# A change to a kernel

A Trainium2 kernel in Tile. Each change is traced through the code before it is run; then its result is given, and at the end why.

## The inputs

From the reference program:

~~~python
kernel_name = 'mk_gnn_preln_d2_gnn_r32_2545f6'
~~~

The reference program's inputs, by name, type and shape:

~~~text
x: float32 [3125, 64]
src: int32 [103125]
dst: int32 [103125]
edge_weight: float32 [103125]
node_vec: float32 [3125]
L0_gnn_w11: float32 [64, 64]
L0_gnn_b11: float32 [64]
L0_gnn_w12: float32 [64, 64]
L0_gnn_b12: float32 [64]
L0_gnn_w21: float32 [64, 128]
L0_gnn_b21: float32 [128]
L0_gnn_w22: float32 [128, 64]
L0_gnn_b22: float32 [64]
L0_gnn_w31: float32 [64, 64]
L0_gnn_b31: float32 [64]
L0_gnn_w32: float32 [64, 64]
L0_gnn_b32: float32 [64]
L1_gnn_init_w: float32 [64, 128]
L1_gnn_init_b: float32 [128]
L1_gnn_te_w1: float32 [128, 128]
L1_gnn_te_b1: float32 [128]
L1_gnn_te_w2: float32 [128, 128]
L1_gnn_te_b2: float32 [128]
L1_gnn_gat_w0: float32 [128, 256]
L1_gnn_att_src0: float32 [8, 32]
L1_gnn_att_dst0: float32 [8, 32]
L1_gnn_gat_b0: float32 [256]
L1_gnn_adj_w0: float32 [128, 256]
L1_gnn_adj_b0: float32 [256]
L1_gnn_bn_g0: float32 [256]
L1_gnn_bn_b0: float32 [256]
L1_gnn_gat_w1: float32 [256, 256]
L1_gnn_att_src1: float32 [8, 32]
L1_gnn_att_dst1: float32 [8, 32]
L1_gnn_gat_b1: float32 [256]
L1_gnn_adj_w1: float32 [256, 256]
L1_gnn_adj_b1: float32 [256]
L1_gnn_bn_g1: float32 [256]
L1_gnn_bn_b1: float32 [256]
L1_gnn_gat_w2: float32 [256, 128]
L1_gnn_att_src2: float32 [8, 16]
L1_gnn_att_dst2: float32 [8, 16]
L1_gnn_gat_b2: float32 [128]
L1_gnn_adj_w2: float32 [256, 128]
L1_gnn_adj_b2: float32 [128]
L1_gnn_bn_g2: float32 [128]
L1_gnn_bn_b2: float32 [128]
L1_gnn_out_w: float32 [128, 64]
L1_gnn_out_b: float32 [64]
~~~

## The kernel

This version passes the check below. Parts that the changes do not touch are left out, as marked.

~~~python
from contextlib import ExitStack
import math
import numpy as np
import concourse.bass as bass
import concourse.tile as tile
from concourse import mybir
from concourse._compat import with_exitstack
F32 = mybir.dt.float32
BF16 = mybir.dt.bfloat16
I32 = mybir.dt.int32
AF = mybir.ActivationFunctionType
ALU = mybir.AluOpType
AX = mybir.AxisListType
PSUM = bass.MemoryType.PSUM
ENG = mybir.EngineType
P = 128
N = 3125
E = 103125
NT = 25
Q = 125
NP = NT * P
D0 = 64
H = 8
LD = 128
GC = 4
GE = GC * P
J = 806
NG = (E + NT * (GE - 1)) // GE
NSLOT = NG * GE
BLK = 512
# ... lines 31 to 33 left out
GAP = 60.0
NEG = -1e30
CAPS = (64, 44, 42, 40, 39, 38, 37, 36, 36, 35, 34, 34, 33, 33, 32, 31, 31, 30, 30, 29, 28, 27, 26, 25, 23)
CMAX = max(CAPS)
# ... lines 38 to 44 stand in the diff
def blocks():
    return [(c, min(BLK, NP - c)) for c in range(0, NP, BLK)]
# ... lines 47 to 52 stand in the diff
        nc, c = self.nc, self.consts
        self.diff = c.tile([P, P], I32, name="diff")
        nc.gpsimd.iota(self.diff, pattern=[[1, P]], base=0, channel_multiplier=-1)
        self.ident = c.tile([P, P], F32, name="ident")
        nc.vector.tensor_scalar(self.ident, self.diff, 0.0, None, op0=ALU.is_equal)
        self.after = c.tile([P, P], F32, name="after")
        nc.vector.tensor_scalar(self.after, self.diff, 0.0, None, op0=ALU.is_gt)
        self.ones = c.tile([P, P], F32, name="ones")
        nc.vector.memset(self.ones, 1.0)
        self.iota = c.tile([P, P], F32, name="iota")
        nc.gpsimd.iota(self.iota, pattern=[[1, P]], base=0, channel_multiplier=0, allow_small_or_imprecise_dtypes=True)
# ... lines 64 to 76 left out
    def row(self, pool, name):
        ap = self.ins[name]
        if len(ap.shape) == 2:
            ap = ap.rearrange("a b -> (a b)")
        t = pool.tile([P, ap.shape[0]], F32, name=name)
# ... lines 82 to 98 stand in the diff
        nc.vector.tensor_mul(sq, self.h, self.h)
        nc.vector.reduce_sum(v, sq, axis=AX.X)
        nc.vector.tensor_scalar(v, v, 1.0 / D0, LN_EPS, op0=ALU.mult, op1=ALU.add)
        nc.scalar.activation(v, v, AF.Sqrt)
        nc.vector.reciprocal(v, v)
# ... lines 104 to 124 stand in the diff
            nc.vector.tensor_scalar(o, o, 0.0, None, op0=ALU.max)
    def embed(self, pool, io, xt):
        nc, ps = self.nc, self.ps
        w1, w2 = self.weight(pool, "L1_gnn_te_w1")[:, 0], self.weight(pool, "L1_gnn_te_w2")[:, 0]
        b1, b2, b0 = (self.column(pool, f"L1_gnn_{n}") for n in ("te_b1", "te_b2", "init_b"))
# ... lines 130 to 137 left out
        for c0, w in blocks():
# ... lines 139 to 151 left out
            p1 = ps.tile([P, BLK], F32, name="p1", tag="mm")
            nc.tensor.matmul(p1[:, :w], w1, k, start=True, stop=True)
            s = io.tile([P, BLK], F32, name="em_s")[:, :w]
            nc.scalar.activation(s, p1[:, :w], AF.Sigmoid, bias=b1)
            nc.vector.scalar_tensor_tensor(s, p1[:, :w], b1, s, op0=ALU.add, op1=ALU.mult)
            p2 = ps.tile([P, BLK], F32, name="p2", tag="mm")
# ... lines 158 to 171 stand in the diff
    def lrelu(self, out, z):
        self.nc.vector.scalar_tensor_tensor(out, z, SLOPE, z, op0=ALU.mult, op1=ALU.max)
    def project(self, pool, io, layer, K, D, xt, xw, als, ald):
        nc, ps = self.nc, self.ps
# ... lines 176 to 179 left out
        S = 5
        for t0 in range(0, NT, S):
# ... lines 182 to 195 left out
    def close(self, pool, io, layer, K, D, xt, yt, parts, spare):
        nc, ps = self.nc, self.ps
# ... lines 198 to 203 left out
        for c0, w in blocks():
# ... lines 205 to 218 left out
        for ko in range(KO):
            y = yt[ko]
            st = pool.tile([P, 4], F32, name="st", bufs=2)
            sq = spare.rearrange("p t w -> p (t w)")[:, :N]
# ... lines 223 to 230 left out
            for c0, w in blocks():
                v = y[:, c0 : c0 + w]
                s = io.tile([P, BLK], F32, name="bn_s", bufs=2)[:, :w]
                nc.vector.tensor_scalar(v, v, st[:, 3:4], bb[:, ko : ko + 1], op0=ALU.mult, op1=ALU.add)
                nc.scalar.activation(s, v, AF.Sigmoid)
# ... lines 236 to 256 stand in the diff
        c = ctx.enter_context(self.tc.tile_pool(name="general", bufs=1))
        self.ps = ctx.enter_context(self.tc.tile_pool(name="ps", bufs=2, space=PSUM))
        self.src = c.tile([P, NG * GC], I32, name="src")
        self.rec = c.tile([P, NG * GC, 4], F32, name="rec")
        self.bins = c.tile([1, NG], I32, name="bins")
        self.table = self.tc.dram_tile([NP, D0], F32, name="table")
    def order_edges(self):
        nc, tc, ps = self.nc, self.tc, self.ps
        rec_d = tc.dram_tile([NSLOT + P, 4], F32, name="rec_d")
        with tc.tile_pool(name="order", bufs=1) as sp:
            nc.gpsimd.memset(self.rec, 0.0)
            nc.gpsimd.memset(self.rec[:, :, 1], -1.0)
            flat = self.rec.rearrange("p s f -> p (s f)")
# ... lines 270 to 288 left out
            run = sp.tile([P, 1 + NT * J], F32, name="run")
# ... lines 290 to 303 left out
            pp = ps.tile([P, 2, NT], F32, name="pp", tag="mm")
# ... lines 305 to 315 left out
            base = sp.tile([P, NT], F32, name="base")
# ... lines 317 to 354 left out
    def gather(self, out, table, column, idx=None):
        idx = self.src if idx is None else idx
# ... lines 357 to 366 left out
        nc, ps, L = self.nc, self.ps, f"L0_gnn_%s{layer}%d"
        w1, w2 = self.weight(pool, L % ("w", 1))[:, 0], self.weight(pool, L % ("w", 2))[:, 0]
        b1, b2 = self.column(pool, L % ("b", 1)), self.row(pool, L % ("b", 2))
        F = w1.shape[1]
        acc = pool.tile([D0, NT, P], F32, name="gin_acc", bufs=2)
        for t in range(NT):
            pt = ps.tile([D0, P], F32, name="pt", tag="tr")
# ... lines 374 to 378 left out
            pa = ps.tile([D0, P], F32, name="pa", tag="agg")
# ... lines 380 to 388 left out
        for c0, w in blocks():
# ... lines 390 to 395 left out
        nc, tc, ps = self.nc, self.tc, self.ps
# ... lines 397 to 428 left out
    def gat(self, pool, io, layer, K, D, xt, yt):
        nc, tc, ps = self.nc, self.tc, self.ps
        C, W, S = D // H, D + H, 5
        acc = pool.tile([P, NT, W], F32, name="acc")
# ... lines 433 to 437 left out
        for t0, t1 in self.project(pool, io, layer, K, D, xt, acc, als, ald):
# ... lines 439 to 441 left out
        pt = ps.tile([P, P], F32, name="pt", tag="tr")
# ... lines 443 to 445 left out
        pt = ps.tile([P, H], F32, name="pt", tag="tr")
        nc.tensor.transpose(pt, m1.to_broadcast([H, P]), self.ident[:H, :H])
        nc.vector.tensor_copy(m8, pt)
        own = pool.tile([P, NT, H], F32, name="own")
# ... lines 450 to 456 left out
        nc.vector.reduce_max(far, z, axis=AX.XY)
        pt = ps.tile([1, P], F32, name="pt", tag="tr")
        nc.tensor.transpose(pt, far, self.ident)
        nc.vector.reduce_max(far[:1], pt, axis=AX.X)
        flag = pool.tile([1, 1], I32, name="flag")
# ... lines 462 to 469 left out
        nc.vector.tensor_scalar(own, own, 0.0, None, op0=ALU.min)
        nc.scalar.activation(own, own, AF.Exp)
        for t0 in range(0, NT, S):
# ... lines 473 to 475 left out
        for g in range(NG):
            rows = io.tile([P, GC, W], F32, name="rows", bufs=4)
            for c in range(GC):
                self.gather(rows[:, c], tab, g * GC + c)
            to = io.tile([P, GC, P], F32, name="to", bufs=3)
# ... lines 481 to 500 left out
            pa = ps.tile([P, W], F32, name="pa", tag="agg")
# ... lines 502 to 509 left out
        nc.vector.reciprocal(own, als)
        def parts(t0, n):
            a = acc[:, t0 : t0 + n, :D].rearrange("p t (h c) -> p t h c", c=C)
            nc.vector.tensor_tensor(a, a, own[:, t0 : t0 + n, :, None].to_broadcast([P, n, H, C]), op=ALU.mult)
            return [acc[:, t0 : t0 + n, :D]]
        self.close(pool, io, layer, K, D, xt, yt, parts, acc)
# ... lines 516 to 530 stand in the diff
            def load(name, dt, fill):
                t, ap = sp.tile([P, J], dt, name=f"in_{name}"), self.ins[name]
                nc.vector.memset(t, fill)
                for a, b in ((0, 112), (112, 127)):
# ... lines 535 to 542 stand in the diff
            rows_d = tc.dram_tile([P, J], F32, name="dst_rows")
            nc.sync.dma_start(rows_d, d)
            src, wgt = load("src", I32, 0), load("edge_weight", F32, 0.0)
            both = sp.tile([P, J + 1, 2], F32, name="both")
            nc.gpsimd.tensor_copy(both[:, :J, 0], src)
            nc.gpsimd.tensor_copy(both[:, :J, 1], wgt)
# ... lines 549 to 556 stand in the diff
            nc.vector.reduce_max(bad[:, 0:1], step[:, 1:], axis=AX.X)
            ends = sp.tile([P, 2, P], F32, name="ends")
            for i, j in enumerate((0, J - 1)):
                pt = ps.tile([P, P], F32, name="pt", bufs=2)
                nc.tensor.transpose(pt, d[:, j : j + 1].to_broadcast([P, P]), self.ident)
                nc.vector.tensor_copy(ends[:, i], pt)
            firsts, lasts = ends[:, 0], ends[:, 1]
            over = sp.tile([P, P - 1], F32, name="over")
# ... lines 565 to 568 left out
            under = sp.tile([P, NT, P], F32, name="under")
# ... lines 570 to 572 left out
            row = sp.tile([P, NT], F32, name="row")
# ... lines 574 to 605 left out
    def rank(self, sp, ps, count, caps, bad):
        nc = self.nc
        bins = sp.tile([P, BINS], F32, name="bins")
        nc.gpsimd.iota(bins, pattern=[[-1, BINS]], base=CMAX, channel_multiplier=0, allow_small_or_imprecise_dtypes=True)
        oh = sp.tile([P, BINS, NT], F32, name="oh")
        nc.vector.tensor_tensor(
            oh, bins[:, :, None].to_broadcast([P, BINS, NT]), count[:, None, :].to_broadcast([P, BINS, NT]), op=ALU.is_equal
        )
        flat = oh.rearrange("p d t -> p (d t)")
        ahead = sp.tile([P, BINS * NT], F32, name="ahead")
        tot = sp.tile([P, BINS * NT], F32, name="tot")
        for c0 in range(0, BINS * NT, BLK):
            w = min(BLK, BINS * NT - c0)
            for lhs, o in ((self.after, ahead), (self.ones, tot)):
                pp = ps.tile([P, BLK], F32, name="pp", tag="pp", bufs=2)
                nc.tensor.matmul(pp[:, :w], lhs, flat[:, c0 : c0 + w], start=True, stop=True)
                nc.scalar.copy(o[:, c0 : c0 + w], pp[:, :w])
        run = sp.tile([P, BINS * NT], F32, name="run")
        nc.vector.tensor_tensor_scan(
            run, self.ones[:, :1].to_broadcast([P, BINS * NT]), tot, 0.0, op0=ALU.mult, op1=ALU.add
        )
        most = sp.tile([P, BINS], F32, name="most")
        nc.vector.memset(most, float(NP))
        for t in reversed([t for t in range(NT) if caps[t] < CMAX]):
            nc.vector.memset(most[:, : CMAX - caps[t]], float(t * P))
        upto = run.rearrange("p (d t) -> p d t", t=NT)[:, :, NT - 1]
        nc.vector.tensor_sub(most, upto, most)
        nc.vector.reduce_max(bad, most, axis=AX.X)
        nc.vector.tensor_sub(run, run, tot)
        nc.vector.tensor_add(run, run, ahead)
        nc.vector.tensor_mul(run, run, flat)
        pl = sp.tile([P, NT], F32, name="pl")
        nc.vector.reduce_sum(pl, run.rearrange("p (d t) -> p t d", t=NT), axis=AX.X)
        nc.vector.tensor_copy(self.place, pl)
    def slots(self):
        nc, tc = self.nc, self.tc
# ... lines 642 to 659 stand in the diff
            nodei = sp.tile([P, NT], I32, name="nodei")
            nc.vector.tensor_copy(nodei, node[:, :, 0])
            at = sp.tile([P, NT], I32, name="at")
            nc.vector.tensor_scalar(at, node[:, :, 1], 2.0, None, op0=ALU.mult)
            deg = sp.tile([P, NT], F32, name="deg_at")
# ... lines 665 to 672 stand in the diff
                    out=sw[:, c].rearrange("p k f -> p (k f)"), out_offset=None, in_=one,
# ... lines 674 to 826 stand in the diff
            st = self.nc.gpsimd.indirect_dma_start(
                out=table, out_offset=bass.IndirectOffsetOnAxis(ap=idx, axis=0), in_=row, in_offset=None
            )
            if group:
                self.tc.declare_no_dep(st.ins, group=group, reason="each has a row of its own")
                self.tc.add_to_no_dep_group(group, st.ins)
# ... lines 833 to 836 left out
    def gin(self, pool, io, layer, last, h, out):
        nc, ps, L = self.nc, self.ps, f"L0_gnn_%s{layer}%d"
        ap = self.ins[L % ("w", 1)]
        F = ap.shape[1]
        w1 = pool.tile([2 * D0, F], F32, name=f"gin_w{layer}")
        for i in range(2):
# ... lines 843 to 874 stand in the diff
        name = lambda n: f"L1_gnn_{n}{layer}"
        tab = tc.dram_tile([N + 1, W], F32, name=f"tab{layer}")
        ald_d = tc.dram_tile([NP, H], F32, name=f"ald{layer}")
        dense = tc.dram_tile([KO, P, NP], F32, name=f"gat_dense{layer}")
        res = tc.dram_tile([NP, D], F32, name=f"gat_res{layer}")
        more = tc.dram_tile([NP, D + 2 * H], F32, name=f"gat_more{layer}")
        with ExitStack() as ctx:
# ... lines 882 to 928 left out
            with tc.tile_pool(name=f"gat_sum{layer}", bufs=2) as io, tc.tile_pool(
# ... lines 930 to 932 left out
            with tc.tile_pool(name=f"gat_io{layer}", bufs=2) as io, tc.tile_pool(
                name=f"gat_ps_io{layer}", bufs=3, space=PSUM
            ) as ps:
                self.close_rows(pool, io, ps, D, yt, stat, back, dense, res, more, bg, bb, xt[0])
    def add_edges(self, io, ps, layer, D, xt, yt, xw, ald, stat, tab, ald_d, res, more):
        nc = self.nc
# ... lines 939 to 954 stand in the diff
            last = io.tile([P, 2, W], F32, name="last")[:Q]
            return [(0, HALF, tiles[2 * t % 3]), (HALF, HALF, tiles[(2 * t + 1) % 3]), (2 * HALF, 2, last)]
        def logits(name, n, rows=P):
            a = ps.tile([P, BLK], F32, name=name, tag=name)[:rows]
            half = BLK // 2
            e = a[:, BLK - n * H :] if n * H > half else a[:, half : half + n * H]
# ... lines 961 to 966 left out
        def weigh(t, now):
            l, e = logits("le1", NS, Q)
            wide = [Q, NS, H]
            for s0, n, rows in now:
                nc.vector.tensor_tensor(
                    l[:, s0 : s0 + n], rows[:, :, D:], ald[:, t, None, :].to_broadcast([Q, n, H]), op=ALU.add
                )
            nc.vector.tensor_tensor(l, l, self.void[:Q, t, :, None].to_broadcast(wide), op=ALU.add)
            bend(l, NS)
            self.exps(l, e, stat[:, t])
            return e
# ... lines 978 to 991 left out
            at = io.tile([P, H], F32, name="at", bufs=3)
# ... lines 993 to 995 left out
                rows = io.tile([P, SG, W], F32, name="rows", bufs=MORE[0] // SG + 1)
# ... lines 997 to 1071 left out
        res, more = (a[:N].rearrange("(t p) d -> p t d", p=Q) for a in (res, more))
# ... lines 1073 to 1086 left out
        for b, t0 in enumerate(range(0, NT, 4)):
# ... lines 1088 to 1133 left out
def gats(tc, k, xts):
    tc.nc.vector.memset(xts[0][0][:, N:], 0.0)
    cur, nxt = xts
    for layer, (K, D) in enumerate(GATS):
        with tc.tile_pool(name=f"gat{layer}", bufs=1) as gp, tc.tile_pool(name=f"gat_io{layer}", bufs=2) as io:
            k.gat(gp, io, layer, K, D, cur, nxt)
        cur, nxt = nxt, cur
    with tc.tile_pool(name="end", bufs=1) as gp:
        k.finish(gp, gp, cur[0])
# ... lines 1143 to 1148 stand in the diff
        k.norm_relu(gp)
        k.store_rows(k.table, k.h, 0, NT)
        k.embed(gp, io, xts[0][0])
        for layer in (1, 2, 3):
            k.gin(gp, io, layer, layer == 3)
        k.norm_relu(gp)
        k.add_features(gp, io, xts[0][0])
    gats(tc, k, xts)
@with_exitstack
def fast(ctx: ExitStack, tc: tile.TileContext, k):
# ... lines 1159 to 1171 stand in the diff
                k.gin(gp, io, layer, layer == 3, *h)
                h.reverse()
            k.h = h[0]
            k.norm_relu(gp)
        with tc.tile_pool(name="fadd_ps", bufs=2, space=PSUM) as k.ps:
            k.add_features(gp, gp, cur[0])
    tc.nc.vector.memset(cur[0][:, N:], 0.0)
    for layer, (K, D) in enumerate(GATS):
        k.gat(layer, K, D, cur, nxt)
        cur, nxt = nxt, cur
    with tc.tile_pool(name="end", bufs=1) as gp, tc.tile_pool(name="end_ps", bufs=2, space=PSUM) as k.ps:
        k.finish(gp, gp, cur[0])
# ... lines 1184 to 1190 stand in the diff
    go = tc.nc.values_load(
        k.flag[:1, :1], min_val=0, max_val=1, skip_runtime_bounds_check_because="a comparison's result"
    )
# ... lines 1194 to 1208 left out
    ins = {
        n[3:]: nc.dram_tensor(n, a.shape, mybir.dt.from_np(a.dtype), kind="ExternalInput").ap() for n, a in arrays.items()
    }
# ... lines 1212 to 1216 left out
~~~

## The check

Each version is built for the chip and then run in the instruction-level simulator with its race detector on. The run must end, and the outputs must be finite and agree with the reference within bounds. A version can fail by a data race, a semaphore race, a deadlock, NaN or inf, wrong values, a read of memory that it has not written, or a refusal by the build. The simulator fills memory that was never written with NaN and refuses most reads of bytes that still belong to an earlier tile. Tile gives a tile its slot at its first write; tiles of one tag take their slots in the order in which the code first writes them, while other ready work may be reordered; a deadlock over slots is found when the kernel is built. The race detector takes semaphore waits and drains, with what follows from them, as order. Queue order serves between TensorE's matmuls and transposes, except in the row-tile case below; on another engine it does not order a compute instruction's write after an earlier compute instruction's read, whatever the distance. It also counts as data races, when nothing orders them, two engines on one PSUM bank and 32-partition quadrant, reads included; two matmuls from different row tiles of one tiling mode into one bank and quadrant; and two Pool instructions in which different Q7 cores both read or both write the same 16 partitions, the cores being counted from each operand's start partition. A wait on an engine's compute instruction covers its earlier compute instructions. Most reads of SBUF or PSUM bytes last written under another tensor's name are refused, padding included.

## Change 1, to the kernel above

~~~diff
--- before.py
+++ after.py
@@ -38,7 +38,9 @@
 NC = sum(CAPS)
 BINS = CMAX + 1
 MORE = (44, 24, 22, 21, 20, 19, 18, 17, 17, 16, 16, 15, 15, 14, 14, 13, 13, 13, 12, 11, 11, 10, 10, 8, 7)
+NM = sum(MORE)
 RMAX = 48
+LEFT = [min(RMAX, c - 10) for c in CAPS]
 SHIFT = 10
 SG = 8
 IN_BLOCKS = "a count of block starts, between 1 and 25, less 1"
@@ -47,6 +49,7 @@
 class Base:
     def __init__(self, ctx, tc, ins, out):
         self.tc, self.nc, self.ins, self.out = tc, tc.nc, ins, out
+        self.B = P
         self.consts = ctx.enter_context(tc.tile_pool(name="consts", bufs=1))
         self.constants()
     def constants(self):
@@ -82,17 +85,18 @@
         self.nc.scalar.dma_start(t, ap.partition_broadcast(P))
         return t
     def load_x(self):
-        nc, x = self.nc, self.ins["x"]
-        full = N // P * P
-        nc.vector.memset(self.x[:, NT - 1], 0.0)
-        nc.scalar.dma_start(self.x[:, : NT - 1], x[:full].rearrange("(t p) d -> p t d", p=P))
-        nc.scalar.dma_start(self.x[: N - full, NT - 1], x[full:])
+        nc, x, B = self.nc, self.ins["x"], self.B
+        full = N // B
+        if full < NT:
+            nc.vector.memset(self.x[:, full], 0.0)
+            nc.scalar.dma_start(self.x[: N - full * B, full], x[full * B :])
+        nc.scalar.dma_start(self.x[:, :full], x[: full * B].rearrange("(t p) d -> p t d", p=B))
     def norm_relu(self, pool):
         nc = self.nc
-        wide = [P, NT, D0]
-        m = pool.tile([P, NT], F32, name="ln_m")
-        v = pool.tile([P, NT], F32, name="ln_v")
-        sq = pool.tile(wide, F32, name="ln_sq")
+        wide = [self.B, NT, D0]
+        m = pool.tile([P, NT], F32, name="ln_m")[: self.B]
+        v = pool.tile([P, NT], F32, name="ln_v")[: self.B]
+        sq = pool.tile([P, NT, D0], F32, name="ln_sq")[: self.B]
         nc.vector.reduce_sum(m, self.x, axis=AX.X)
         nc.vector.tensor_scalar(m, m, 1.0 / D0, None, op0=ALU.mult)
         nc.vector.tensor_tensor(self.h, self.x, m[:, :, None].to_broadcast(wide), op=ALU.subtract)
@@ -104,21 +108,22 @@
         nc.vector.tensor_tensor(self.h, self.h, v[:, :, None].to_broadcast(wide), op=ALU.mult)
         nc.vector.tensor_scalar(self.h, self.h, 0.0, None, op0=ALU.max)
     def store_rows(self, table, rows, t0, t1):
-        self.nc.sync.dma_start(table[t0 * P : t1 * P].rearrange("(t p) d -> p t d", p=P), rows[:, t0:t1])
+        B = self.B
+        self.nc.sync.dma_start(table[t0 * B : t1 * B].rearrange("(t p) d -> p t d", p=B), rows[:, t0:t1])
     def mlp(self, io, acc, weights, F, last, t0, out):
-        nc, ps = self.nc, self.ps
+        nc, ps, B = self.nc, self.ps, self.B
         w1, w2, b1, b2 = weights
         w = acc.shape[1]
-        n = w // P
+        n = w // B
         p1 = ps.tile([F, BLK], F32, name="p1", tag="mm")
         nc.tensor.matmul(p1[:, :w], w1, acc, start=True, stop=True)
         h1 = io.tile([F, BLK], F32, name="gin_h1", bufs=2)
         nc.scalar.activation(h1[:, :w], p1[:, :w], AF.Relu, bias=b1)
-        p2 = ps.tile([P, BLK // P, D0], F32, name="p2", tag="mm")
+        p2 = ps.tile([P, BLK // P, D0], F32, name="p2", tag="mm")[:B]
         for i in range(n):
-            nc.tensor.matmul(p2[:, i], h1[:, i * P : (i + 1) * P], w2, start=True, stop=True)
+            nc.tensor.matmul(p2[:, i], h1[:, i * B : (i + 1) * B], w2, start=True, stop=True)
         o = out[:, t0 : t0 + n]
-        nc.vector.tensor_tensor(o, p2[:, :n], b2[:, None, :].to_broadcast([P, n, D0]), op=ALU.add)
+        nc.vector.tensor_tensor(o, p2[:, :n], b2[:B, None, :].to_broadcast([B, n, D0]), op=ALU.add)
         if last:
             nc.vector.tensor_add(self.x[:, t0 : t0 + n], self.x[:, t0 : t0 + n], o)
         else:
@@ -158,14 +163,16 @@
             nc.tensor.matmul(p2[:, :w], w2, s, start=True, stop=True)
             nc.scalar.activation(xt[:, c0 : c0 + w], p2[:, :w], AF.Identity, bias=b20)
     def add_features(self, pool, io, xt):
-        nc, ps = self.nc, self.ps
+        nc, ps, B = self.nc, self.ps, self.B
         w0 = self.weight(pool, "L1_gnn_init_w")[:, 0]
-        for c0, w in blocks():
+        for t0 in range(0, NT, 4):
+            n = min(4, NT - t0)
+            c0, w = t0 * B, n * B
             ht = io.tile([D0, BLK], F32, name="ht")
-            for i in range(w // P):
-                pt = ps.tile([D0, P], F32, name="pt", tag="tr")
-                nc.tensor.transpose(pt, self.h[:, c0 // P + i], self.ident)
-                nc.scalar.copy(ht[:, i * P : (i + 1) * P], pt)
+            for i in range(n):
+                pt = ps.tile([D0, P], F32, name="pt", tag="tr")[:, :B]
+                nc.tensor.transpose(pt, self.h[:, t0 + i], self.ident[:B, :B])
+                nc.scalar.copy(ht[:, i * B : (i + 1) * B], pt)
             p = ps.tile([P, BLK], F32, name="p1", tag="mm")
             nc.tensor.matmul(p[:, :w], w0, ht[:, :w], start=True, stop=True)
             nc.vector.tensor_add(xt[:, c0 : c0 + w], xt[:, c0 : c0 + w], p[:, :w])
@@ -236,21 +243,21 @@
                 nc.vector.tensor_mul(v, v, s)
             nc.vector.memset(y[:, N:], 0.0)
     def finish(self, pool, io, xt):
-        nc, ps = self.nc, self.ps
+        nc, ps, B = self.nc, self.ps, self.B
         w, b = self.weight(pool, "L1_gnn_out_w")[:, 0], self.row(pool, "L1_gnn_out_b")
-        full = N // P
+        full = N // B
         for t0 in range(0, NT, 4):
             n = min(4, NT - t0)
-            p = ps.tile([P, 4, D0], F32, name="p2", tag="mm")
+            p = ps.tile([P, 4, D0], F32, name="p2", tag="mm")[:B]
             for i in range(n):
-                nc.tensor.matmul(p[:, i], xt[:, (t0 + i) * P : (t0 + i + 1) * P], w, start=True, stop=True)
+                nc.tensor.matmul(p[:, i], xt[:, (t0 + i) * B : (t0 + i + 1) * B], w, start=True, stop=True)
             o = self.x[:, t0 : t0 + n]
-            nc.vector.tensor_tensor(o, o, b[:, None, :].to_broadcast([P, n, D0]), op=ALU.add)
+            nc.vector.tensor_tensor(o, o, b[:B, None, :].to_broadcast([B, n, D0]), op=ALU.add)
             nc.vector.tensor_tensor(o, o, p[:, :n], op=ALU.add)
             if t0 + n <= full:
                 self.store_rows(self.out, self.x, t0, t0 + n)
             else:
-                self.nc.sync.dma_start(self.out[full * P :], self.x[: N - full * P, full])
+                self.nc.sync.dma_start(self.out[full * B :], self.x[: N - full * B, full])
 class General(Base):
     def __init__(self, base, ctx):
         self.__dict__.update(base.__dict__)
@@ -516,15 +523,16 @@
 class Fast(Base):
     def __init__(self, base, ctx):
         self.__dict__.update(base.__dict__)
+        self.B, self.x = Q, base.x[:Q]
         self.keep = ctx.enter_context(self.tc.tile_pool(name="keep", bufs=1))
         self.node = self.keep.tile([P, NT, 4], I32, name="node")
         self.place = self.keep.tile([P, NT], I32, name="place")
         self.flag = self.keep.tile([1, 1], I32, name="flag")
-        self.bad = self.keep.tile([P, 8], F32, name="bad")
+        self.bad = self.keep.tile([P, 6], F32, name="bad")
         self.edges = self.tc.dram_tile([P * J + P, 2], F32, name="edges")
-        self.adj = self.tc.dram_tile([NP * NP + NC * P, 1], F32, name="adj")
-        self.hot = self.tc.dram_tile([NT, Q, NP], F32, name="hot")
-        self.adj_rows = self.adj[: NP * NP].rearrange("(s d) f -> s (d f)", d=NP)
+        self.adj = self.tc.dram_tile([N * N + NM * P, 1], F32, name="adj")
+        self.hot = self.tc.dram_tile([NT, Q, N], F32, name="hot")
+        self.adj_rows = self.adj[: N * N].rearrange("(s d) f -> s (d f)", d=N)
     def search(self):
         nc, tc = self.nc, self.tc
         with tc.tile_pool(name="search", bufs=1) as sp, tc.tile_pool(name="search_ps", bufs=1, space=PSUM) as ps:
@@ -535,8 +543,6 @@
                     nc.sync.dma_start(t[a:b], ap[a * J : b * J].rearrange("(p j) -> p j", j=J))
                 nc.sync.dma_start(t[127:128, : E - 127 * J], ap[127 * J :].rearrange("(p j) -> p j", p=1))
                 return t
-            zero = sp.tile([P, NP], F32, name="zero")
-            nc.gpsimd.memset(zero, 0.0)
             dst = load("dst", I32, 1 << 20)
             d = sp.tile([P, J], F32, name="d")
             nc.vector.tensor_copy(d, dst)
@@ -549,8 +555,6 @@
             nc.gpsimd.memset(both[:, J], 0.0)
             nc.scalar.dma_start(self.edges[: P * J].rearrange("(p j) f -> p j f", j=J), both[:, :J])
             nc.scalar.dma_start(self.edges[P * J :], both[:, J])
-            for t in range(NT):
-                nc.scalar.dma_start(self.adj_rows[t * P : (t + 1) * P], zero)
             bad = self.bad
             step = sp.tile([P, J], F32, name="step")
             nc.vector.tensor_sub(step[:, 1:], d[:, : J - 1], d[:, 1:])
@@ -642,18 +646,22 @@
         keep = self.keep
         self.perm = keep.tile([P, NT], I32, name="perm")
         self.idx = keep.tile([P, NT, RMAX], I32, name="idx")
-        self.lane = keep.tile([P, NT, NT], F32, name="lane")
         self.void = keep.tile([P, NT, NT + 1], F32, name="void")
         self.none = keep.tile([1, 256 + H], F32, name="none")
-        self.celli = keep.tile([P, NC], I32, name="celli")
-        self.val = keep.tile([P, NC], F32, name="val")
+        self.own = keep.tile([P, 1], F32, name="own")
+        celli = keep.tile([P, NM], I32, name="celli")
+        val = keep.tile([P, NM], F32, name="val")
         nc.vector.memset(self.none[:, :256], 0.0)
         nc.vector.memset(self.none[:, 256:], NEG)
+        nc.vector.tensor_scalar(self.own, self.diff[:, :1], -1.0, None, op0=ALU.mult)
         first = [sum(CAPS[:t]) for t in range(NT)]
         spans = [slice(first[t], first[t] + CAPS[t]) for t in range(NT)]
+        NF = (NT + 7) // 8 * 8
         by_place = tc.dram_tile([NP, 4], I32, name="by_place")
+        tops_d = tc.dram_tile([NP, 2 * NF], F32, name="tops_d")
+        rows_d = tc.dram_tile([NP, 2 * RMAX + 1], F32, name="rows_d")
+        self.lane_d = tc.dram_tile([NT, NT, Q], BF16, name="lane_d")
         with tc.tile_pool(name="slots", bufs=1) as sp, tc.tile_pool(name="slots_ps", bufs=1, space=PSUM) as ps:
-            under = [sp.tile([P, NT, CMAX], F32, name=f"under{i}") for i in range(2)]
             self.scatter(by_place, [(self.node[:, t], self.place[:, t : t + 1]) for t in range(NT)])
             node = sp.tile([P, NT, 4], I32, name="node_at")
             nc.sync.dma_start(node, by_place.rearrange("(t p) f -> p t f", p=P))
@@ -665,8 +673,16 @@
             nc.vector.tensor_copy(deg, node[:, :, 2])
             k = sp.tile([P, CMAX], F32, name="k")
             nc.gpsimd.iota(k, pattern=[[1, CMAX]], base=0, channel_multiplier=0, allow_small_or_imprecise_dtypes=True)
+            slot = sp.tile([P, NC], F32, name="slot")
+            nc.gpsimd.iota(slot, pattern=[[1, NC]], base=0, channel_multiplier=0, allow_small_or_imprecise_dtypes=True)
+            ends = sp.tile([P, NT], F32, name="ends")
+            nc.gpsimd.iota(ends, pattern=[[Q, NT]], base=Q + 1, channel_multiplier=0, allow_small_or_imprecise_dtypes=True)
+            nc.vector.tensor_scalar(ends, ends, float(1 << SHIFT), None, op0=ALU.mult)
             sw = sp.tile([P, NC, 2], F32, name="sw")
             taken = sp.tile([P, NC], F32, name="taken")
+            src = sp.tile([P, NC], F32, name="src")
+            key = sp.tile([P, NC], F32, name="key")
+            wgt = sp.tile([P, NC], F32, name="wgt")
             one = self.edges.rearrange("e f -> (e f)").rearrange("(e f) -> e f", f=1)
             for t, c in enumerate(spans):
                 nc.gpsimd.indirect_dma_start(
@@ -674,153 +690,153 @@
                     in_offset=bass.IndirectOffsetOnAxis(ap=at[:, t : t + 1], axis=0),
                 )
                 nc.vector.tensor_scalar(taken[:, c], k[:, : CAPS[t]], deg[:, t : t + 1], None, op0=ALU.is_lt)
-            src = sp.tile([P, NC], F32, name="src")
-            nc.vector.scalar_tensor_tensor(src, sw[:, :, 0], -float(NP), taken, op0=ALU.add, op1=ALU.mult)
-            wgt = sp.tile([P, NC], F32, name="wgt")
-            nc.vector.tensor_tensor(wgt, sw[:, :, 1], taken, op=ALU.mult)
-            nodef = sp.tile([P, NT], F32, name="nodef")
-            nc.vector.tensor_copy(nodef, node[:, :, 0])
-            spare = sp.tile([P, NC], F32, name="spare")
-            nc.gpsimd.iota(
-                spare, pattern=[[P, NC]], base=NP * NP, channel_multiplier=1, allow_small_or_imprecise_dtypes=True
-            )
-            cell = sp.tile([P, NC], F32, name="cell")
+            def keys(t0, t1):
+                c = slice(spans[t0].start, spans[t1 - 1].stop)
+                nc.vector.scalar_tensor_tensor(src[:, c], sw[:, c, 0], 1.0, taken[:, c], op0=ALU.add, op1=ALU.mult)
+                nc.vector.tensor_tensor(wgt[:, c], sw[:, c, 1], taken[:, c], op=ALU.mult)
+                nc.vector.scalar_tensor_tensor(
+                    key[:, c], src[:, c], float(1 << SHIFT), slot[:, c], op0=ALU.mult, op1=ALU.add
+                )
+                nc.vector.tensor_tensor(key[:, c], key[:, c], taken[:, c], op=ALU.mult)
+            def wide(a, b):
+                return sp.tile([P, CMAX * RMAX], F32, name="wide", bufs=2)[:, : a * b].rearrange("p (a b) -> p a b", b=b)
+            def weights(out, of, at):
+                a, b = of.shape[1], at.shape[1]
+                shape = [P, a, b]
+                u = wide(a, b)
+                nc.vector.tensor_tensor(
+                    u, of[:, :, None].to_broadcast(shape), at[:, None, :].to_broadcast(shape), op=ALU.is_equal
+                )
+                nc.vector.tensor_tensor(u, u, wgt[:, c][:, None, :].to_broadcast(shape), op=ALU.mult)
+                nc.vector.reduce_sum(out, u, axis=AX.X)
+            tops = sp.tile([P, NT, 2, NF], F32, name="tops")
+            nc.vector.memset(tops, -1.0)
             for t, c in enumerate(spans):
-                nc.vector.tensor_scalar(cell[:, c], src[:, c], float(NP), None, op0=ALU.add)
-                nc.vector.tensor_scalar(
-                    cell[:, c], cell[:, c], float(NP), nodef[:, t : t + 1], op0=ALU.mult, op1=ALU.add
-                )
-            nc.vector.tensor_sub(cell, cell, spare)
-            celli, val = self.celli, self.val
-            src_p = ps.tile([P, NC], F32, name="src_p")
-            nc.scalar.copy(src_p, src)
-            wgt_p = ps.tile([P, NC + CMAX], F32, name="wgt_p")
-            nc.scalar.copy(wgt_p[:, :NC], wgt)
-            order = sp.tile([P, CMAX], F32, name="order")
-            nc.vector.tensor_scalar(order, k, -1.0, float(CMAX), op0=ALU.mult, op1=ALU.add)
-            nc.scalar.copy(wgt_p[:, NC:], order)
-            order_p = wgt_p[:, NC:]
-            def weigh(t):
-                n, c = CAPS[t], spans[t]
-                wide = [P, n, n]
-                same, part = (
-                    sp.tile([P, CMAX * CMAX], F32, name=m, bufs=b)[:, : n * n].rearrange("p (i j) -> p i j", j=n)
-                    for m, b in (("same", 2), ("part", 1))
-                )
+                if t % 5 == 0:
+                    keys(t, t + 5)
+                n = CAPS[t]
+                shape = [P, NT, n]
+                u = wide(NT, n)
                 nc.vector.tensor_tensor(
-                    same, src[:, c, None].to_broadcast(wide), src_p[:, None, c].to_broadcast(wide), op=ALU.is_equal
-                )
-                nc.vector.tensor_tensor(part, same, order_p[:, None, :n].to_broadcast(wide), op=ALU.mult)
-                again = sp.tile([P, CMAX], F32, name="again", bufs=2)[:, :n]
-                nc.vector.reduce_max(again, part, axis=AX.X)
-                nc.vector.tensor_tensor(again, again, order_p[:, :n], op=ALU.is_equal)
-                nc.vector.tensor_tensor(again, again, taken[:, c], op=ALU.mult)
-                nc.vector.tensor_tensor(again, again, cell[:, c], op=ALU.mult)
-                nc.vector.tensor_tensor(celli[:, c], again, spare[:, c], op=ALU.add)
-                nc.vector.tensor_tensor(same, same, wgt_p[:, None, c].to_broadcast(wide), op=ALU.mult)
-                nc.vector.reduce_sum(val[:, c], same, axis=AX.X)
-            def put(t):
-                for q in range(spans[t].start, spans[t].stop):
-                    self.scatter(self.adj, [(val[:, q : q + 1], celli[:, q : q + 1])], "adj")
-            for t in range(3):
-                weigh(t)
-                put(t)
-            key = sp.tile([P, NC], F32, name="key")
-            slot = sp.tile([P, NC], F32, name="slot")
-            nc.gpsimd.iota(slot, pattern=[[1, NC]], base=0, channel_multiplier=0, allow_small_or_imprecise_dtypes=True)
-            ends = sp.tile([P, NT], F32, name="ends")
-            nc.gpsimd.iota(ends, pattern=[[Q, NT]], base=Q + 1, channel_multiplier=0, allow_small_or_imprecise_dtypes=True)
-            nc.vector.tensor_scalar(ends, ends, float(1 << SHIFT), None, op0=ALU.mult)
-            nc.vector.tensor_scalar(key, src, float(NP + 1), float(1 << SHIFT), op0=ALU.add, op1=ALU.mult)
-            nc.vector.tensor_add(key, key, slot)
-            nc.vector.tensor_mul(key, key, taken)
-            key_p = ps.tile([P, NC], F32, name="key_p")
-            nc.scalar.copy(key_p, key)
-            NF = (NT + 7) // 8 * 8
-            tops = sp.tile([P, NT, NF], F32, name="tops")
-            nc.vector.memset(tops, -1.0)
+                    u, key[:, None, c].to_broadcast(shape), ends[:, :, None].to_broadcast(shape), op=ALU.is_lt
+                )
+                nc.vector.tensor_tensor(u, u, key[:, None, c].to_broadcast(shape), op=ALU.mult)
+                nc.vector.reduce_max(tops[:, t, 0, :NT], u, axis=AX.X)
+                weights(tops[:, t, 1, :NT], tops[:, t, 0, :NT], key[:, c])
+                self.scatter(tops_d, [(tops[:, t].rearrange("p a f -> p (a f)"), nodei[:, t : t + 1])], "tops")
             more = sp.tile([P, NT], F32, name="more")
-            row = sp.tile([P, NT, RMAX + 1], F32, name="row")
+            over = sp.tile([P, NT], F32, name="over")
+            row = sp.tile([P, NT, 2 * RMAX + 1], F32, name="row")
             nc.vector.memset(row, 0.0)
-            nc.vector.tensor_copy(row[:, :, RMAX], nodef)
-            for t, c in enumerate(spans):
-                n = CAPS[t]
-                wide = [P, NT, n]
-                u = under[t % 2][:, :, :n]
-                nc.vector.tensor_tensor(
-                    u, key_p[:, None, c].to_broadcast(wide), ends[:, :, None].to_broadcast(wide), op=ALU.is_lt
-                )
-                nc.vector.tensor_tensor(u, u, key_p[:, None, c].to_broadcast(wide), op=ALU.mult)
-                nc.vector.reduce_max(tops[:, t, :NT], u, axis=AX.X)
+            nc.vector.tensor_copy(row[:, :, 2 * RMAX], node[:, :, 0])
             for t, c in enumerate(spans):
                 for i in range(0, NF, 8):
-                    nc.vector.match_replace(key[:, c], tops[:, t, i : i + 8], key[:, c], 0.0)
+                    nc.vector.match_replace(key[:, c], tops[:, t, 0, i : i + 8], key[:, c], 0.0)
                 left = sp.tile([P, CMAX], F32, name="left", bufs=2)[:, : CAPS[t]]
                 nc.vector.tensor_scalar(
                     left, key[:, c], 0.0, 0.0, op0=ALU.is_gt, op1=ALU.add, accum_out=more[:, t : t + 1]
                 )
-                for i in range(0, min(CAPS[t], RMAX), 8):
+                nc.vector.tensor_scalar(over[:, t : t + 1], more[:, t : t + 1], -float(LEFT[t]), None, op0=ALU.add)
+                for i in range(0, LEFT[t], 8):
                     nc.vector.max(row[:, t, i : i + 8], key[:, c])
                     nc.vector.match_replace(key[:, c], row[:, t, i : i + 8], key[:, c], 0.0)
-            self.rank(sp, ps, more, MORE, self.bad[:, 4:5])
-            worst = sp.tile([P, 2], F32, name="worst")
-            nc.vector.reduce_max(worst[:, 0:1], self.bad[:, :5], axis=AX.X)
-            pt = ps.tile([1, P], F32, name="pt1", tag="pp", bufs=2)
-            nc.tensor.transpose(pt, worst[:, 0:1], self.ident)
-            nc.vector.reduce_max(worst[:1, 1:2], pt, axis=AX.X)
-            nc.vector.tensor_scalar(self.flag, worst[:1, 1:2], 0.0, None, op0=ALU.is_le)
-            for t in range(3, NT):
-                weigh(t)
-            for t in range(3, 8):
-                put(t)
-            tops_d = tc.dram_tile([NP, NF], F32, name="tops_d")
-            rows_d = tc.dram_tile([NP, RMAX + 1], F32, name="rows_d")
-            self.scatter(tops_d, [(tops[:, t], nodei[:, t : t + 1]) for t in range(NT)], "tops")
-            self.scatter(rows_d, [(row[:, t], self.place[:, t : t + 1]) for t in range(NT)], "rows")
-            for t in range(8, NT):
-                put(t)
-            lanes = sp.tile([P, NT, NF], F32, name="lanes")[:Q]
-            nc.sync.dma_start(lanes, tops_d[:N].rearrange("(t p) f -> p t f", p=Q))
-            rows = sp.tile([P, NT, RMAX + 1], F32, name="rows_at")
-            nc.sync.dma_start(rows, rows_d.rearrange("(t p) f -> p t f", p=P))
-            int_ = sp.tile([P, NT, RMAX], I32, name="int")
+            lanes = sp.tile([P, NT, 2, NF], F32, name="lanes")[:Q]
+            nc.sync.dma_start(lanes, tops_d[:N].rearrange("(t p) (a f) -> p t a f", p=Q, a=2))
             block = sp.tile([P, NT], F32, name="block")
             nc.gpsimd.iota(block, pattern=[[Q, NT]], base=1, channel_multiplier=0, allow_small_or_imprecise_dtypes=True)
-            lane, void = self.lane[:Q], self.void[:Q]
-            nc.vector.tensor_copy(int_[:Q, :, :NT], lanes[:, :, :NT])
+            int_ = sp.tile([P, NT, RMAX], I32, name="int")
+            void, lane = self.void[:Q], lanes[:, :, 0, :NT]
+            nc.vector.tensor_copy(int_[:Q, :, :NT], lane)
             nc.vector.tensor_scalar(int_[:Q, :, :NT], int_[:Q, :, :NT], SHIFT, None, op0=ALU.arith_shift_right)
             nc.vector.tensor_copy(lane, int_[:Q, :, :NT])
             nc.vector.tensor_sub(lane, lane, block[:Q, None, :].to_broadcast([Q, NT, NT]))
             nc.vector.memset(void, 0.0)
             nc.vector.tensor_scalar(void[:, :, :NT], lane, 0.0, NEG, op0=ALU.is_lt, op1=ALU.mult)
-            nc.vector.tensor_copy(self.perm, rows[:, :, RMAX])
-            nc.vector.tensor_copy(int_, rows[:, :, :RMAX])
-            nc.vector.tensor_scalar(int_, int_, SHIFT, None, op0=ALU.arith_shift_right)
-            src = sp.tile([P, NT, RMAX], F32, name="src_at")
-            nc.vector.tensor_copy(src, int_)
-            off = sp.tile([P, NT, RMAX], F32, name="off")
-            nc.vector.tensor_scalar(off, src, 0.0, float(N + 1), op0=ALU.is_equal, op1=ALU.mult)
-            nc.vector.scalar_tensor_tensor(self.idx, src, -1.0, off, op0=ALU.add, op1=ALU.add)
-    def hots(self, pool, ps):
+            by_src = [sp.tile([NT, N], d, name=f"by_src{i}") for i, d in enumerate((BF16, F32))]
+            for i, o in enumerate(by_src):
+                for t0 in range(0, NT, 4):
+                    n = min(4, NT - t0)
+                    pt = ps.tile([P, BLK], F32, name="pt", tag=f"by{i}", bufs=3)[:NT, : n * Q]
+                    for j in range(n):
+                        nc.tensor.transpose(pt[:, j * Q : (j + 1) * Q], lanes[:, t0 + j, i, :NT], self.ident[:Q, :Q])
+                    nc.scalar.copy(o[:, t0 * Q : (t0 + n) * Q], pt)
+            nc.sync.dma_start(self.lane_d.rearrange("t s d -> s t d"), by_src[0].rearrange("s (t d) -> s t d", d=Q))
+            with tc.tile_pool(name="more", bufs=1) as rp:
+                self.rank(rp, ps, more, MORE, self.bad[:, 4:5])
+            nc.vector.reduce_max(self.bad[:, 5:6], over, axis=AX.X)
+            worst = sp.tile([P, 2], F32, name="worst")
+            nc.vector.reduce_max(worst[:, 0:1], self.bad, axis=AX.X)
+            pt = ps.tile([1, P], F32, name="pt1", tag="pp", bufs=2)
+            nc.tensor.transpose(pt, worst[:, 0:1], self.ident)
+            nc.vector.reduce_max(worst[:1, 1:2], pt, axis=AX.X)
+            nc.vector.tensor_scalar(self.flag, worst[:1, 1:2], 0.0, None, op0=ALU.is_le)
+            def sources(rows, n):
+                nc.vector.tensor_copy(int_[:, :, :n], rows)
+                nc.vector.tensor_scalar(int_[:, :, :n], int_[:, :, :n], SHIFT, None, op0=ALU.arith_shift_right)
+                nc.vector.tensor_copy(rows, int_[:, :, :n])
+            sources(row[:, :, :RMAX], RMAX)
+            for t, c in enumerate(spans):
+                weights(row[:, t, RMAX : RMAX + LEFT[t]], row[:, t, : LEFT[t]], src[:, c])
+                self.scatter(rows_d, [(row[:, t], self.place[:, t : t + 1])], "rows")
+            with tc.tile_pool(name="build", bufs=1) as sp:
+                pick = [sp.tile([NT, NT, Q], d, name=f"pick{i}") for i, d in enumerate((BF16, F32))]
+                for a in pick:
+                    nc.vector.tensor_copy(a, self.ident[:NT, :NT, None].to_broadcast([NT, NT, Q]))
+                for s in range(NT):
+                    a = sp.tile([P, N], F32, name="a", bufs=2)[:Q]
+                    for c0 in range(0, N, 4 * Q):
+                        w = min(4 * Q, N - c0)
+                        of = []
+                        for i, b in enumerate(by_src):
+                            p = ps.tile([P, BLK], F32, name="by", tag=f"by{i}", bufs=3)[:Q, :w]
+                            nc.tensor.matmul(p, pick[i][:, s], b[:, c0 : c0 + w], start=True, stop=True)
+                            if i == 0:
+                                by = sp.tile([P, 4 * Q], BF16, name="at_src", bufs=3)[:Q, :w]
+                                nc.scalar.copy(by, p)
+                                p = by
+                            of.append(p)
+                        nc.vector.scalar_tensor_tensor(
+                            a[:, c0 : c0 + w], of[0], self.own[:Q], of[1], op0=ALU.is_equal, op1=ALU.mult
+                        )
+                    nc.scalar.dma_start(self.adj_rows[s * Q : (s + 1) * Q], a)
+                rows = sp.tile([P, NT, 2 * RMAX + 1], F32, name="rows_at")
+                nc.sync.dma_start(rows, rows_d.rearrange("(t p) f -> p t f", p=P))
+                there, vals, nodef = rows[:, :, :RMAX], rows[:, :, RMAX : 2 * RMAX], rows[:, :, 2 * RMAX]
+                spare = sp.tile([P, NT, RMAX], F32, name="spare")
+                for t in range(NT):
+                    nc.gpsimd.iota(
+                        spare[:, t], pattern=[[P, RMAX]], base=N * N + sum(MORE[:t]) * P, channel_multiplier=1,
+                        allow_small_or_imprecise_dtypes=True,
+                    )
+                shape = [P, NT, RMAX]
+                cell = sp.tile(shape, F32, name="cell")
+                nc.vector.tensor_scalar(cell, there, -1.0, float(N), op0=ALU.add, op1=ALU.mult)
+                nc.vector.tensor_tensor(cell, cell, nodef[:, :, None].to_broadcast(shape), op=ALU.add)
+                nc.vector.tensor_sub(cell, cell, spare)
+                some = sp.tile(shape, F32, name="some")
+                nc.vector.memset(some[:, :, RMAX - 1], 0.0)
+                nc.vector.tensor_tensor(
+                    some[:, :, : RMAX - 1], there[:, :, : RMAX - 1], there[:, :, 1:], op=ALU.is_gt
+                )
+                nc.vector.tensor_mul(cell, cell, some)
+                for t in range(NT):
+                    m0 = sum(MORE[:t])
+                    c = slice(m0, m0 + MORE[t])
+                    nc.vector.tensor_tensor(celli[:, c], cell[:, t, : MORE[t]], spare[:, t, : MORE[t]], op=ALU.add)
+                    nc.vector.tensor_copy(val[:, c], vals[:, t, : MORE[t]])
+                    for q in range(c.start, c.stop):
+                        self.scatter(self.adj, [(val[:, q : q + 1], celli[:, q : q + 1])], "adj")
+                nc.vector.tensor_copy(self.perm, nodef)
+                nc.vector.tensor_scalar(some, there, 0.0, float(N + 1), op0=ALU.is_equal, op1=ALU.mult)
+                nc.vector.scalar_tensor_tensor(self.idx, there, -1.0, some, op0=ALU.add, op1=ALU.add)
+    def hots(self, pool):
         nc = self.nc
-        lane_d = self.tc.dram_tile([NT, NT, P], BF16, name="lane_d")
-        lanes = pool.tile([NT, NT, P], BF16, name="lanes_t")
-        nc.vector.memset(lanes, -1.0)
-        for t0 in range(0, NT, 4):
-            n = min(4, NT - t0)
-            pt = ps.tile([P, BLK], F32, name="pt", tag="mm")[:NT].rearrange("p (t d) -> p t d", d=P)
-            for i in range(n):
-                nc.tensor.transpose(pt[:, i, :Q], self.lane[:Q, t0 + i], self.ident[:Q, :Q])
-            nc.scalar.copy(lanes[:, t0 : t0 + n, :Q], pt[:, :n, :Q])
-        nc.sync.dma_start(lane_d.rearrange("t s d -> s t d"), lanes)
-        own = pool.tile([P, 1], F32, name="own")
-        nc.vector.tensor_scalar(own, self.diff[:, :1], -1.0, None, op0=ALU.mult)
-        flat = lane_d.rearrange("t s d -> t (s d)")
+        flat = self.lane_d.rearrange("t s d -> t (s d)")
         for t in range(NT):
-            row = pool.tile([P, NP], BF16, name="row", bufs=2)[:Q]
+            row = pool.tile([P, N], BF16, name="row", bufs=2)[:Q]
             nc.sync.dma_start(row, flat[t].partition_broadcast(Q))
-            one = pool.tile([P, NP], F32, name="one", bufs=2)[:Q]
-            nc.vector.tensor_scalar(one, row, own[:Q], None, op0=ALU.is_equal)
+            one = pool.tile([P, N], F32, name="one", bufs=2)[:Q]
+            nc.vector.tensor_scalar(one, row, self.own[:Q], None, op0=ALU.is_equal)
             nc.scalar.dma_start(self.hot[t], one)
     def scatter(self, table, rows, group="place"):
         for row, idx in rows:
@@ -843,32 +859,34 @@
             nc.sync.dma_start(w1[i * D0 : (i + 1) * D0], ap)
         w2 = self.weight(pool, L % ("w", 2))[:, 0]
         b1, b2 = self.column(pool, L % ("b", 1)), self.row(pool, L % ("b", 2))
+        B = 4 * Q
         for t0, t1 in ((0, 8), (8, 16), (16, NT)):
-            n = (t1 - t0) * P
-            pa = ps.tile([2 * D0, 3, BLK], F32, name="pa", tag="gin").rearrange("p b c -> p (b c)")
-            cols = [(c, min(BLK, n - c)) for c in range(0, n, BLK)]
+            n = (t1 - t0) * Q
+            pa = ps.tile([2 * D0, 3, BLK], F32, name="pa", tag="gin")
+            cols = [(c, min(B, n - c)) for c in range(0, n, B)]
             for s0 in range(0, NT, 2):
                 two = range(s0, min(s0 + 2, NT))
                 tiles = []
                 for s in two:
-                    a = io.tile([P, 9 * P], F32, name="adj_t", bufs=8)
-                    nc.sync.dma_start(a[:, :n], self.adj_rows[s * P : (s + 1) * P, t0 * P : t1 * P])
+                    a = io.tile([P, 9 * Q], F32, name="adj_t", bufs=8)[:Q]
+                    nc.sync.dma_start(a[:, :n], self.adj_rows[s * Q : (s + 1) * Q, t0 * Q : t1 * Q])
                     tiles.append(a)
                 for c, w in cols:
                     for i, s in enumerate(two):
                         nc.tensor.matmul(
-                            pa[i * D0 : (i + 1) * D0, c : c + w], h[:, s], tiles[i][:, c : c + w], start=s0 == 0,
+                            pa[i * D0 : (i + 1) * D0, c // B, :w], h[:, s], tiles[i][:, c : c + w], start=s0 == 0,
                             stop=s0 + i >= NT - 2 and i == 1,
                         )
             for t in range(t0, t1):
-                c = (t - t0) * P
+                c = (t - t0) * Q
                 nc.tensor.matmul(
-                    pa[:D0, c : c + P], h[:, t], self.ident, start=False, stop=(c + P) % BLK == 0 or t == t1 - 1
+                    pa[:D0, c // B, c % B : c % B + Q], h[:, t], self.ident[:Q, :Q], start=False,
+                    stop=(c + Q) % B == 0 or t == t1 - 1,
                 )
             for c, w in cols:
                 acc = io.tile([2 * D0, BLK], F32, name="gin_acc", bufs=2)
-                nc.scalar.copy(acc[:, :w], pa[:, c : c + w])
-                self.mlp(io, acc[:, :w], (w1, w2, b1, b2), F, last, t0 + c // P, out)
+                nc.scalar.copy(acc[:, :w], pa[:, c // B, :w])
+                self.mlp(io, acc[:, :w], (w1, w2, b1, b2), F, last, t0 + c // Q, out)
     def gat(self, layer, K, D, xt, yt):
         nc, tc = self.nc, self.tc
         C, W, KO = D // H, D + H, D // P
@@ -939,16 +957,16 @@
         C, W = D // H, D + H
         HALF = NT // 2
         NS = NT + 1
-        hot = [xt[0]] + [io.tile([P, NP], F32, name=f"hot{i}", bufs=1) for i in range(2)]
+        hot = [xt[0]] + [io.tile([P, N], F32, name=f"hot{i}", bufs=1) for i in range(2)]
         tiles = [a[:Q, : HALF * W].rearrange("p (s w) -> p s w", w=W) for a in (xt[1], yt[0], yt[1])]
         def load(t):
-            nc.sync.dma_start(hot[t % 3][:Q], self.hot[t])
+            nc.sync.dma_start(hot[t % 3][:Q, :N], self.hot[t])
         def gather(t, s0, n, rows):
             for i in range(0, n, 2):
                 g = ps.tile([P, 2, BLK], F32, name="g", tag="g", bufs=2)
                 for j in range(2):
                     s = s0 + i + j
-                    one = hot[t % 3][:Q, s * P : s * P + Q] if s < NT else self.ident[:Q, :Q]
+                    one = hot[t % 3][:Q, s * Q : (s + 1) * Q] if s < NT else self.ident[:Q, :Q]
                     nc.tensor.matmul(g[:Q, j, :W], one, xw[:, t if s == NT else s], start=True, stop=True)
                 nc.scalar.copy(rows[:, i : i + 2], g[:Q, :, :W])
         def parts(t):
@@ -1143,6 +1161,7 @@
 @with_exitstack
 def general(ctx: ExitStack, tc: tile.TileContext, base):
     k = General(base, ctx)
+    k.load_x()
     k.order_edges()
     xts = features(tc, ctx, k)
     with tc.tile_pool(name="gin", bufs=1) as gp, tc.tile_pool(name="gin_io", bufs=2) as io:
@@ -1159,13 +1178,14 @@
     pool = ctx.enter_context(tc.tile_pool(name="xts", bufs=1))
     cur, nxt = ([pool.tile([P, NP], F32, name=f"xt{i}{j}") for j in range(2)] for i in range(2))
     with tc.tile_pool(name="fgin", bufs=1) as gp, tc.tile_pool(name="fgin_io", bufs=2) as io:
-        h = [gp.tile([P, NT, D0], F32, name=f"h{i}") for i in range(2)]
+        h = [gp.tile([P, NT, D0], F32, name=f"h{i}")[:Q] for i in range(2)]
+        k.load_x()
         with tc.tile_pool(name="hots_ps", bufs=3, space=PSUM) as k.ps:
             k.h = h[0]
             k.norm_relu(gp)
             k.embed(gp, io, cur[0])
             with tc.tile_pool(name="hots", bufs=1) as hp:
-                k.hots(hp, k.ps)
+                k.hots(hp)
         tc.no_sync_barrier()
         with tc.tile_pool(name="fgin_ps", bufs=2, space=PSUM) as k.ps:
             for layer in (1, 2, 3):
@@ -1184,7 +1204,6 @@
 @with_exitstack
 def gnn_kernel(ctx: ExitStack, tc: tile.TileContext, ins, out):
     base = Base(ctx, tc, ins, out)
-    base.load_x()
     k = Fast(base, ctx)
     k.search()
     k.slots()
~~~

### Trace

1. Hunks in order.
- Constants: `NM`, `LEFT`.
- `Base`: `self.B = P`. `load_x`, `norm_relu`, `store_rows`, `mlp`, `add_features` and `finish` use blocks of B rows.
- `Fast.__init__`: B = 125, `self.x = base.x[:Q]`, `bad` 8 to 6 columns, `adj` and `hot` sized by N.
- `search`: the `zero` tile and its 25 DMAs go.
- `slots`: rewritten. New `lane_d`, `by_src`, pools `more` and `build`, PSUM tags `by0`/`by1` (3 buffers each), local `celli`/`val` of NM columns.
- `hots` reads `lane_d`; `gin` and `add_edges` use stride Q.
- `load_x` moves into both branches.

2. Constants. MORE sums to 400, so NM = 400; CAPS sums to 857 = NC. LEFT is 48, 34, 32, ..., 13. `adj` holds 3125² + 400·128 = 9,816,825 cells, below 2^24, so fp32 cell arithmetic stays exact. The largest key is 3125·1024 + 856 = 3,200,856, also exact.

3. `load_x`. Fast: `full` = 25 = NT, no tail, one DMA fills `x[:125, :25]`. General: `full` = 24; memset of block 24, then rows 0..52 of it, then blocks 0..23. Is x read before either? `search` and `slots` do not read it; the first printed readers are the `norm_relu` calls, after `k.load_x()`. Tile sees the base tile in both branches. Closed.

4. `finish`. Fast: `t0 + n <= 25` always holds, so every block is stored as t·125+p, matching the load. General: t0 = 20 gives 24 <= 24, and t0 = 24 takes the tail of 53 rows. `add_features`: Fast columns reach 3125, and `memset(cur[0][:, N:], 0.0)` covers the rest. The transpose is [125,64] with a 125-square identity, output [64,125]. Legal.

5. `slots`, first loop. `keys(0,5)` covers spans 0..4, then 5..9, up to 20..24; `sw` and `taken` are complete by then. src = (s+1)·taken, key = src·1024+slot, zero where not taken. `weights` takes `c` from the enclosing function: does a stale `c` reach it? Both calls sit in `for t, c in enumerate(spans)`, and the `c` in `keys` is local, so it is current. `wide` reads `sp`, which the `build` pool rebinds only after the last `weights` call. Its largest use is 48·64 = 3072 = CMAX·RMAX.

6. Top weights: `tops[:, t, 1]` sums wgt where key equals the top. Keys are unique; a zero top meets only slots with wgt 0. An empty source block repeats an earlier top, with a nonzero weight. Does it leak into `adj`? lane = source − 125·s is then negative and never equals `own` (0..127). BF16 keeps 0..124 exact and keeps negatives negative. Closed.

7. Leftovers. `max` writes 8 descending values: for LEFT 34, i = 32 writes columns 32..39; for LEFT 48 the last is 40..47, inside the key half. More leftovers than LEFT make `over` positive, hence `bad[:, 5:6]` and the general branch. Duplicate edges: `weights(row..., src[:, c])` sums all weights of one source, the top's included. `some` keeps only the last of equal neighbours, and that cell overwrites the block-built value with the full sum. With MORE[0] = 44, column 43 still has column 44 to compare with, so the zeroed column 47 loses nothing. Zeros go to unique spare cells.

8. Readers of `bad`: `reduce_max(worst[:, 0:1], self.bad)` reads columns 0..5. Column 4 comes from `rank`, column 5 from `over`; 0..3 were read as part of `[:, :5]` before, and their remaining writers are left out. No new unwritten column.

9. `lanes` loads `tops_d[:N]` as [125, 25, 2, 32]. The 25 scatters go through `nodei`, a permutation of 3200 rows, each 64 wide, so all is written. The "tops" group drops edges between scatters only, not the edge to the load. `rows_d` is likewise filled through the new `place`. `int_[:Q, :, :25]` is written before its shift.

10. `by_src[i][s, t·125+d]`: transposes of [125,25] into [25,125] columns, 4 per bank (500 fp32 of 512); the copy reads `n * Q` columns, all written. `lane_d` is filled for all t, s, d. `hots` takes row t as (s d) and compares with `own`; `add_edges` uses `s * Q : (s + 1) * Q`. The layouts agree. `own` = −(0−p) = p.

11. `build`. `pick[:, s]` is [25,125] with row s ones, so out[q, :] = by_src[s, :]. Trips c0 = 0, 500, ..., 3000, the last with w = 125. BF16 pairs with BF16 and F32 with F32. Does the `scalar_tensor_tensor` take two PSUM inputs? The Trainium skill's PSUM page allows a VectorE instruction one tensor input there. `p = by` makes in0 the SBUF copy and only `of[1]` is PSUM. Legal. ScalarE reads a `by0` bank, VectorE a `by1` bank; each tile fills a bank, and reuse waits for the reader.

12. PSUM banks in `slots_ps`: 3 + 3 + `pp` 2 = 8 of 8. `pt1` shares `pp`. Slot cycle? Each `by` tile is consumed within its trip, in code order; no cycle.

13. SBUF at `build`. slots: small tiles about 1.9 KB, five NC tiles 17,140, sw 6,856, wide 24,576, tops and lanes 12,800, row 9,700, int 4,800, by_src 18,750: about 96.5 KB. build: pick 18,750, a 25,000, at_src 3,000, rows_at 9,700, three of 4,800: 70,850. keep about 12.3 KB, constants with x about 9 KB. Total near 188,600 bytes of about 208 KiB. `more` (about 26 KB) is closed by then.

14. Does `adj` have a race? All 25 `adj_rows` DMAs write N·N cells through the tracked tile, replacing the removed zero fill. The Trainium skill's DMA page says only a completion semaphore orders two DMAs; the "adj" group waives order only between its scatters, whose cells are distinct (unique source per destination, unique spares). The first scatter waits for the fills, and the later ones follow it on the same issuing queue. `gin` reads come later through the same tile.

15. `gin`. Ranges give n = 1000, 1000, 1125; cols 500, 500, 125. Index `c // B` gives banks 0, 1, 2. For t = 24, c = 1000: bank 2, offset 0, stop true. The start at s0 = 0 clears quadrants 0-1 for i = 0 and 2-3 for i = 1, so neither half erases the other. `mlp` w = 500 gives n = 4, and w = 125 gives n = 1. The destination block `t0 + c // Q` is 16, 20, 24.

16. `add_edges`: `hot[t % 3][:Q, :N]` suits both the NP-wide xt[0] and the N-wide tiles. The left-out lines of `gat` are unchanged.

17. Weighing: no step left a fault. The riskiest new access is the scatter into `adj` over rows just built, closed by the tracked `dma_start(self.adj_rows[...], a)` together with `some`, which makes each cell unique. The residual risk is in left-out lines and in x being first written inside a branch. The forecast is a pass.

Verdict before the run: it passes the check (chance of passing: 80 in 100).

### Result

The version passed the check. It also gave the right result on a Trainium2 chip.

## Why change 1 passed

A near version failed with a data race:

~~~text
RaceCondition: Single-core race (core 0)
WRITE(adj_79) without proper synchronization with prior op WRITE(adj_79) that updates DMASW5_49 to 256, but this WRITE only waited on DMASW5_49 >= 240. Both are SDMA packets (numbered per (queue, engine) ring, over the whole run, in the order their producers registered them): prior is packet #125 on SWDGE queue 0 (qPoolDynamic) engine 4; current is packet #126 on SWDGE queue 0 (qPoolDynamic) engine 4: same ring (engine 4), but no packet from #125 up to (not including) #126 carries DMB or WB, and a bit on the later packet itself orders nothing before it. Remedy: DMB or WB on the earlier packet  [cut]
[cut]
~~~

From that version to this one:

~~~diff
--- before.py
+++ after.py
@@ -815,5 +815,8 @@
                 nc.vector.tensor_sub(cell, cell, spare)
                 some = sp.tile(shape, F32, name="some")
-                nc.vector.tensor_scalar(some, there, 0.0, None, op0=ALU.is_gt)
+                nc.vector.memset(some[:, :, RMAX - 1], 0.0)
+                nc.vector.tensor_tensor(
+                    some[:, :, : RMAX - 1], there[:, :, : RMAX - 1], there[:, :, 1:], op=ALU.is_gt
+                )
                 nc.vector.tensor_mul(cell, cell, some)
                 for t in range(NT):
~~~

The riskiest place is the group of column scatters into `adj`. `scatter` calls `declare_no_dep` for them, so nothing orders one against the next, and every real cell must be named once. `key` has one entry per edge slot, so parallel edges give leftovers with the same source. `max` emits keys in descending order, so after the shift these stand side by side in `there`. The `is_gt` comparison of `there[:, :, : RMAX - 1]` with `there[:, :, 1:]` marks only the last of a run. The others become 0 and fall back to their own `spare` cell. `weights(..., src[:, c])` has already given each copy the full sum, so dropping copies loses no weight.

The near version marked every entry above 0.0. Two copies then named the same cell in two scatters. The message shows this: two WRITEs of `adj_79` from `qPoolDynamic`, the later waiting for `>= 240` where 256 was needed. The part of the message that is printed names no cell. In the columns that are scattered, though, the two masks differ only where a source equals its right neighbour, so the pair is a duplicated source.

The deciding rule is on the DMA page and in the message: the writes of two DMAs to the same bytes on one ring are unordered without a completion wait. Both copies would carry the same sum, so harm on a chip is doubtful; not run.

The trace in hindsight. Steps 7 and 14 decided it: `some` "keeps only the last of equal neighbours", and the "adj" group waives order only between scatters with distinct cells. Recounted and holding: 857 and 400 columns, 9,816,825 cells, largest key 3,200,856, eight PSUM banks, 70,850 bytes for `build`. The pass settles the doubts on first writes of x inside a branch and on space. Step 8 (the writers of `bad` 0..3) and step 16 (`gat`) rested partly on left-out lines.

To carry over. When scatters are declared free of dependencies on each other, check that no two of them can name the same cell, duplicates in the input included; if a mask removes duplicates by comparing neighbours, check that the list is sorted and that the kept copy carries the whole sum.
